# A change to a kernel

A Trainium2 kernel in raw Bass. Each change is traced through the code before it is run; then its result is given, and at the end why.

## The inputs

From the reference program:

~~~python
kernel_name = 'mk_flamingo_gated_d1_seqx_r2_c97a7b'
~~~

The reference program's inputs, by name, type and shape:

~~~text
x: float32 [8, 224, 512]
ctx_1024: float32 [8, 750, 512]
mask_Bx1xSxS2_ik0: int32 [8, 1, 224, 750]
g_xattn: float32 [1]
g_ffn: float32 [1]
L0_xattn_W_q: float32 [512, 512]
L0_xattn_W_k: float32 [512, 512]
L0_xattn_W_v: float32 [512, 512]
L0_xattn_W_o: float32 [512, 512]
L0_ffn_gate_w: float32 [8, 512]
L0_ffn_w_gate: float32 [8, 2048, 512]
L0_ffn_w_up: float32 [8, 2048, 512]
L0_ffn_w_down: float32 [8, 512, 2048]
~~~

## The kernel

This version passes the check below. Parts that the changes do not touch are left out, as marked.

~~~python
# ... lines 1 to 4 stand in the diff
F32R = mybir.dt.float32r
BF16 = mybir.dt.bfloat16
I32 = mybir.dt.int32
U32 = mybir.dt.uint32
ALU = mybir.AluOpType
ACT = mybir.ActivationFunctionType
AX_X = mybir.AxisListType.X
ds = bass.ds
B, S, D = 8, 224, 512
S2 = 750
H, DK = 16, 32
E, I = 8, 2048
TOPK = S // E * 2
P = 128
DC = D // P
QP, QC = 112, S // 112
KP, KC = 125, S2 // 125
KN = 376
SK = 2 * KN
HG, NG = 4, H // 4
VH = 8
VT = KC // 2
PAIR = 2 * S
SCALE = float(DK) ** -0.5
EPS = 1e-5
MASKED = -(2.0 ** 100)
SLOTS = B * TOPK
RP, RG = 2 * TOPK, B // 2
IC = I // P
UNIT = 2 * DC * P
GU, DU = IC, IC // 2
NU = GU + DU
# ... lines 37 to 42 stand in the diff
C_SEL = C_SIN + S
C_EVEN = C_SEL + RG * E
C_ODD = C_EVEN + 1
C_BASE = C_ODD + 1
C_END = C_BASE + 1
BE = B * E
ROTATE = [(d + DK // 2) % DK for d in range(DK)]
# ... lines 50 to 55 stand in the diff
    xn_rows = nc.dram_tensor("xn_rows", (B * S, D), F32, kind="Internal").ap()
    out_rows = out.rearrange("b s d -> (b s) d")
    with ExitStack() as top:
        def sem(name):
            return top.enter_context(nc.semaphore(name))
        def sb(stack, name, shape, dt=F32):
            return stack.enter_context(nc.sbuf_tensor(name, shape, dt))
        def ps(stack, name, shape, dt=F32):
            return stack.enter_context(nc.psum_tensor(name, shape, dt))
        cst = sb(top, "cst", [P, C_END])
        ident = cst[:, C_ID:C_ID + P]
        cos, sin = cst[:, C_COS:C_COS + S], cst[:, C_SIN:C_SIN + S]
# ... lines 68 to 95 stand in the diff
        wsplit_hi, wsplit_lo, pads_set = sem("wsplit_hi"), sem("wsplit_lo"), sem("pads_set")
        ctx_in = [sem(f"ctx_in{j}") for j in range(2)]
        ctx_hi, ctx_lo = sem("ctx_hi"), [sem(f"ctx_lo{j}") for j in range(2)]
        k_made, v_made = sem("k_made"), [sem(f"v_made{j}") for j in range(2)]
        k_free = [sem(f"k_free{j}") for j in range(2)]
# ... lines 101 to 108 stand in the diff
            return NG * i + NG // 2 * j + g // 2
        def following(i, j):
            return (i, 1) if j == 0 else (i + 1, 0)
        with nc.Block() as block:
# ... lines 113 to 120 stand in the diff
                    sp.dma_start(c_raw[j][:], ctxT[ds(2 * i + j, 1)].rearrange("o p c n -> p (o c) n")).then_inc(ctx_in[j], 16)
                def store_k(i, j, g):
                    hold(klo_done[g % 2], turn(i, j, g) + 1)
                    sp.dma_start(kd[ds(2 * i + j, 1), g].rearrange("o h p n -> p (o h) n"), k_split[g % 2][:].bitcast(F32)).then_inc(k_stored[g % 2], 16)
                def store_v(i, j, k):
                    hold(v_copied, 2 * KC * i + KC * j + VT * k + VT)
                    chunks = slice(VT * k, VT * k + VT)
                    sp.dma_start(vd[ds(2 * i + j, 1)].rearrange("o a p (c n) -> p (o a) c n", c=KC)[:, :, chunks],
                                 v_out[:, :, chunks]).then_inc(v_stored[k], 16)
                def pair(i, last):
# ... lines 131 to 141 stand in the diff
                sp.dma_start(wraw[:, 1], wv).then_inc(wv_in, 16)
# ... lines 143 to 157 stand in the diff
                pool.dma_start(cst[:], consts).then_inc(consts_in, 16)
# ... lines 159 to 164 stand in the diff
                    if k == 0:
                        act.wait_ge(wk_in[c], 16)
                    elif c == 0:
                        act.wait_ge(wv_in, 16)
                    nc.scalar.activation(w_hi[:, k, c], wraw[:, k, c], ACT.Copy).then_inc(wsplit_hi, 1)
                def high_ctx(i, j, c):
# ... lines 171 to 175 left out
                    nc.scalar.activation(c_hi[j][:, c, 0:S2], c_raw[j][:, c, :], ACT.Copy).then_inc(ctx_hi, 1)
                def high_k(i, j, g):
                    act.wait_ge(ksum_done, group(i, j, g) + 1)
                    after(act, k_stored[g % 2], 16 * turn(i, j, g))
                    nc.scalar.activation(k_split[g % 2][:, 0], k_cos[g % 2][:], ACT.Copy).then_inc(khi_done, 1)
                def copy_v(i, j, c):
# ... lines 182 to 189 stand in the diff
                            copy_v(i, j, g)
# ... lines 191 to 196 stand in the diff
                    high_w(0, c)
                    high_ctx(0, 0, c)
# ... lines 199 to 201 left out
                nc.scalar.activation(gains[:], graw[:], ACT.Tanh).then_inc(gains_done, 1)
# ... lines 203 to 207 left out
            def _(dve):
# ... lines 209 to 219 left out
                def rotate(i, j, g, between):
                    n, s = group(i, j, g), g % 2
                    raw = k_ps[s][:, :, 0:KN]
# ... lines 223 to 227 left out
                    nc.vector.stream_shuffle(halves(k_rot[s][:]), raw, ROTATE).then_inc(krot_done, 1)
                    nc.vector.tensor_tensor(halves(k_cos[s][:]), raw, halves(cos), ALU.mult).then_inc(k_free[s], 1)
                    dve.wait_ge(krot_done, n + 1)
                    nc.vector.tensor_tensor(k_rot[s][:], k_rot[s][:], sin, ALU.mult).then_inc(ksin_done, 1)
                    between()
# ... lines 233 to 245 stand in the diff
                    low_ctx(0, 0, c)
                for c in range(DC):
# ... lines 248 to 253 stand in the diff
            @block.tensor
            def _(pe):
                pe.wait_ge(pads_set, 2)
                def keys(i, j, g, first):
                    after(pe, k_free[g % 2], turn(i, j, g))
                    w = slice(g * P, g * P + P)
                    for n in range(2):
                        cols = slice(n * KN, n * KN + KN)
                        o = k_ps[g % 2][:, n, 0:KN]
                        for c in range(DC):
                            if first and n == 0:
                                pe.wait_ge(wsplit_lo, c + 1)
                            if g == 0 and n == 0:
                                pe.wait_ge(ctx_lo[j], DC * i + c + 1)
                            nc.tensor.matmul(o, w_hi[:, 0, c, w], c_hi[j][:, c, cols], start=(c == 0), stop=False)
                            nc.tensor.matmul(o, w_hi[:, 0, c, w], c_lo[j][:, c, cols], start=False, stop=False)
# ... lines 270 to 329 stand in the diff
        flags_sb = sb(st, "flags_sb", [QP, 2, 4, QC])
        lg, ex = sb(st, "lg", [QP, QC, E]), sb(st, "ex", [QP, QC, E])
        aff = sb(st, "aff", [QP, QC, B, E])
        lmax, lsum = sb(st, "lmax", [QP, QC]), sb(st, "lsum", [QP, QC])
        aff8 = [sb(st, f"aff8_{j}", [BE, S]) for j in range(2)]
        top_v, top_i = sb(st, "top_v", [BE, TOPK]), sb(st, "top_i", [BE, TOPK], U32)
# ... lines 336 to 359 stand in the diff
        lsub_done, lexp_done, aff_done = sem("lsub_done"), sem("lexp_done"), sem("aff_done")
        x2o_done, rows_stored, out_stored = sem("x2o_done"), sem("rows_stored"), sem("out_stored")
        def tile_of(b, h, pc):
            return NT * b + KC // 2 * h + pc
# ... lines 364 to 372 left out
        def quad_emptied(b, q):
            tiles = [tile_of(b, HG * q, 0) + i for i in range(HG * (KC // 2))]
            last = {emptied(n)[0].name: emptied(n) for n in tiles}
# ... lines 376 to 381 left out
        with nc.Block() as block:
            @block.sync
            def _(sp):
                def hold(s_, v_):
                    if v_ > 0:
                        sp.wait_ge(s_, v_)
                        sp.nop(nofuse=True)
                def load_k(b, h):
                    hold(m_made, NS * b + QC * (h + 2 - KSLOTS))
                    g, k, s = h // HG, h % HG, h % KSLOTS
                    for r, part in ((0, 0), (1, 1), (2, 0)):
                        sp.dma_start(ks[r * WAYS:r * WAYS + WAYS, s:s + 2].bitcast(F32),
                                     kd[ds(b, 1), k:k + 2, part, g * DK:g * DK + DK].rearrange("o g d n -> d (o g) n")).then_inc(ks_in[s // 2], 16)
                def load_v(b, a):
                    hold(pv_done, NG * (b - 1) + VH // HG * (a + 1))
                    sp.dma_start(vs[a][:].rearrange("p c n -> p (c n)"),
                                 vd[ds(b, 1), a].rearrange("o p n -> p (o n)")).then_inc(vs_in[a], 16)
                def load_x(b):
                    hold(xn_done, QC * b)
                    sp.dma_start(x_t[:], x[ds(b, 1)].rearrange("o p c n -> p (o c) n")).then_inc(x_in, 16)
                def load_mq(b):
                    hold(mq_done, b)
                    sp.dma_start(mq_raw[:], maskq[ds(b, 1)].rearrange("o p c n -> p (o c) n")).then_inc(mq_in, 16)
                def load_res(b):
                    hold(rest_free, R_USES * b + 1)
# ... lines 407 to 425 stand in the diff
                            load_x(b + 2)
                        if t == 0 and not first:
                            load_res(b - 1)
                        if t == 2 and not last:
# ... lines 430 to 439 left out
            def _(pool):
                def hold(s_, v_):
                    if v_ > 0:
                        pool.wait_ge(s_, v_)
                        pool.nop(nofuse=True)
                def stack_q(b, g):
                    hold(qlo_done, b + 1)
                    hold(m_made, NS * (b - 1) + QC * (g * HG + HG))
                    for r, part in ((0, q_hi), (1, q_hi), (2, q_lo)):
                        pool.dma_start(qs[r * WAYS:r * WAYS + WAYS, g * HG:g * HG + HG, :].bitcast(F32),
                                     part[g * DK:g * DK + DK].bitcast(F32)).then_inc(qs_in[g], 16)
                def root(b, which, before):
                    hold(mv_done[which], b + 1)
                    hold(rstd_done[which], b)
                    nc.gpsimd.tensor_scalar(var[:, which], mv[:, which, :, 1], EPS, None, ALU.add).then_inc(var_done, 1)
                    hold(var_done, before + 1)
                    nc.gpsimd.tensor_tensor(rstd[:, which], var[:, which], minus_half[:], ALU.pow).then_inc(rstd_done[which], 1)
                def sines(b, n):
                    hold(qrot_done, 2 * b + n + 1)
                    rot = q_rot[:, 2 * n:2 * n + 2]
                    nc.gpsimd.tensor_tensor(rot, rot, sin[:, None, 0:S].broadcast_to((P, 2, S)), ALU.mult).then_inc(qsin_done, 1)
                def spread_parts(b, q):
                    hold(parts_done, NG * b + q + 1)
                    hold(r_made, NG * b + q - 1)
                    nc.gpsimd.tensor_copy(spread[:, q % 2].rearrange("p c (r d) -> p (c r) d", r=HG),
                                          parts[:, q % 2, :, None].broadcast_to((QP, QC * HG, DK))).then_inc(spread_done, 1)
                def store_out(b):
                    hold(x2o_done, QC * b + QC)
                    pool.dma_start(out[ds(b, 1)].rearrange("o (c p) n -> p (o c) n", c=QC), x2o[:]).then_inc(out_stored, 16)
                def store_rows(b):
                    hold(xn2_done, QC * b + QC)
# ... lines 471 to 485 stand in the diff
                            spread_parts(b, t // HG)
                        if not last:
                            if t in (3, 4):
                                sines(b + 1, t - 3)
# ... lines 490 to 513 left out
            def _(act):
# ... lines 515 to 518 left out
                def x_columns(b, n):
                    copy_rows(n, ahead_free, ((ahead_made, F_USES * b + F_XT + n + 1), (rest_free, R_USES * (b - 2) + 1)))
                def x2_columns(b, n):
                    copy_rows(n, rest_free, ((rest_made, R_USES * b + R_XNT + n + 1),))
                def high_q(b):
                    act.wait_ge(qsum_done, b + 1)
                    for g in range(NG):
                        after(act, qs_in[g], 48 * b)
                    nc.scalar.activation(q_hi[:], q_cos[:], ACT.Copy).then_inc(qhi_done, 1)
# ... lines 528 to 534 left out
                def empty(b, h, pc):
# ... lines 536 to 538 left out
                    nc.scalar.activation(e_t[h % (2 * HG)][:, pc], t_ps[tile_of(b, h, pc) % 2][0:KP, 0:PAIR], ACT.Copy).then_inc(t_act, 1)
                def copy_parts(b, q):
                    act.wait_ge(r_made, NG * b + q + 1)
                    nc.scalar.activation(c_r[:], o_ps[:, S:PAIR], ACT.Copy).then_inc(r_copied, 1)
                def logit_exp(b):
# ... lines 544 to 552 stand in the diff
                def body(b, j, first, last):
                    for t in range(H):
                        def next_exp(qc):
                            if t + XLEAD < H:
# ... lines 557 to 586 left out
            def _(dve):
                def hold(s_, v_):
                    if v_ > 0:
                        dve.wait_ge(s_, v_)
                        dve.nop(nofuse=True)
# ... lines 592 to 596 left out
                def moments(b, which, src):
                    for c in range(QC):
                        ins = nc.vector.bn_stats(stats[:, c], src[:, c])
                    done(ins, ahead_step if which == 0 else rest_step, b + 1, alone=True)
                    for c in range(QC):
                        ins = nc.vector.bn_aggr(mv[:, which, c], stats[:, c])
                    ins.then_inc(mv_done[which], 1)
                def norm(b, which, src, dst, s_):
                    dve.wait_ge(rstd_done[which], b + 1)
                    dve.wait_ge(mv_done[which], b + 1)
                    for c in range(QC):
# ... lines 608 to 614 stand in the diff
                def mask_scores(b, h, qc):
                    if h == 0:
                        dve.wait_ge(mq_done, b + 1)
                    dve.wait_ge(m_made, NS * b + QC * h + qc + 1)
                    hold(t_made, tile_of(b, h - SR, KC // 2 - 1) + 1)
                    nc.vector.tensor_tensor_reduce(sm[:, h % SR, qc].rearrange("p (a n) -> p a n", a=2), m_ps[qc][0:QP, :, 0:KN],
                                                   mq[:, qc].rearrange("p (a n) -> p a n", a=2), -SCALE, 3e38, ALU.add, ALU.min,
                                                   least[:, h % KSLOTS, qc:qc + 1]).then_inc(masked[qc], 1)
# ... lines 623 to 638 left out
                def turn_q(b, n):
                    rot, turned = q_rot[:, 2 * n:2 * n + 2], q_cos[:, 2 * n:2 * n + 2]
                    raw = w_ps[:, 0:2 * S].rearrange("p (c s) -> p c s", c=2)
                    after(dve, qhi_done, b)
                    after(dve, qlo_done, b)
                    dve.wait_ge(ahead_made, F_USES * b + F_Q + n + 1)
                    dve.nop(nofuse=True)
                    nc.vector.stream_shuffle(rot, raw, ROTATE).then_inc(qrot_done, 1)
                    nc.vector.tensor_tensor(turned, raw, cos[:, None, 0:S].broadcast_to((P, 2, S)), ALU.mult).then_inc(ahead_free, 1)
                def add_q(b):
                    dve.wait_ge(ahead_free, F_USES * b + F_USES)
                    dve.wait_ge(qsin_done, 2 * b + 2)
                    nc.vector.tensor_tensor(q_cos[:], q_cos[:], q_rot[:], ALU.add).then_inc(qsum_done, 1)
                def low_q(b):
                    dve.wait_ge(qhi_done, b + 1)
                    nc.vector.tensor_tensor(q_lo[:], q_cos[:], q_hi[:], ALU.subtract).then_inc(qlo_done, 1)
# ... lines 655 to 692 left out
                def rounds():
# ... lines 694 to 701 left out
                    for k, col in enumerate((C_EVEN, C_ODD)):
                        half = cst[0:BE, col:col + 1]
                        nc.vector.tensor_scalar(gate_all[:, k], top_v[:], half, None, ALU.mult)
                        nc.vector.tensor_scalar(row_all[:, k], top_i[:], cst[0:BE, C_BASE:C_BASE + 1], half, ALU.add, ALU.mult)
# ... lines 706 to 725 stand in the diff
                    moments(b, 0, x_t)
                def next_norm(b):
                    dve.wait_ge(ahead_made, F_USES * b)
                    norm(b, 0, x_t, xn, xn_done)
# ... lines 730 to 793 left out
            def _(pe):
# ... lines 795 to 800 left out
                def turn_x(b, n):
                    if n == 0:
                        pe.wait_ge(rest_free, 1 if b < 2 else R_USES * (b - 2) + 1)
                    else:
                        pe.wait_ge(ahead_free, F_USES * b + F_XT + n)
                    pe.wait_ge(xn_done, QC * (b + 1))
                    turn(xn, n, ahead_made)
# ... lines 808 to 831 left out
                def logits(b):
                    pe.wait_ge(rest_free, R_USES * b + R_LOGIT + 1)
                    for qc in range(QC):
                        for c in range(DC):
                            mm = nc.tensor.matmul(w_ps[0:QP, qc * E:qc * E + E],
# ... lines 837 to 839 left out
                def turn_affinity():
                    pe.wait_ge(rest_free, R_USES * B + 1)
                    pe.wait_ge(aff_done, QC * B)
                    for qc in range(QC):
                        mm = nc.tensor.transpose(w_ps[0:BE, qc * QP:qc * QP + QP], aff[:, qc].rearrange("p b e -> p (b e)"), ident[0:QP, 0:QP])
                    mm.then_inc(rest_made, 1)
                def scores(b, h, qc):
# ... lines 847 to 851 left out
                    for n in range(2):
                        mm = nc.tensor.matmul(m_ps[qc][0:QP, n, 0:KN], qs[:, h, qc * QP:qc * QP + QP],
                                              ks[:, h % KSLOTS, n * KN:n * KN + KN], start=True, stop=True)
                    mm.then_inc(m_made, 1)
                def turn_rows(b, h, pc):
# ... lines 857 to 862 left out
                    for k in range(2):
                        c = 2 * pc + k
                        for qc in range(QC):
                            a = k * S + qc * QP
                            mm = nc.tensor.transpose(t_ps[n % 2][0:KP, a:a + QP], sm[:, h % SR, qc, c * KP:c * KP + KP], ident[0:QP, 0:QP])
                    mm.then_inc(t_made, 1)
                def turn_parts(b, q):
                    after(pe, cx_done, NG * b + q)
                    pe.wait_ge(spread_done, NG * b + q + 1)
                    for qc in range(QC):
                        mm = nc.tensor.transpose(o_ps[:, S + qc * QP:S + qc * QP + QP], spread[:, q % 2, qc], ident[0:QP, 0:QP])
                    mm.then_inc(r_made, 1)
                def values(b, q, part):
                    a, quad = q // 2, q % 2
                    if part == 0:
# ... lines 878 to 880 left out
                        for s_, v_ in quad_emptied(b, q):
                            pe.wait_ge(s_, v_)
                    for c in range(VPART * part, VPART * part + VPART):
                        for r in range(HG):
                            h = HG * q + r
                            v = slice((h % VH) * DK, (h % VH) * DK + DK)
                            mm = nc.tensor.matmul(o_ps[r * WAYS:r * WAYS + WAYS, 0:S], vs[a][:, c, v],
                                                  e_t[h % (2 * HG)][:, c // 2, c % 2 * S:c % 2 * S + S], start=(c == 0), stop=(c == KC - 1))
# ... lines 889 to 900 stand in the diff
                    pe.wait_ge(att_in, 32)
                def body(b, j, first, last):
                    for t in range(H):
# ... lines 904 to 992 left out
                def hold(s_, v_):
                    sp.wait_ge(s_, v_)
                    sp.nop(nofuse=True)
# ... lines 996 to 1007 left out
                def hold(s_, v_):
                    if not (isinstance(v_, int) and v_ <= 0):
                        pool.wait_ge(s_, v_)
                        pool.nop(nofuse=True)
# ... lines 1012 to 1201 left out
    consts = np.zeros((P, C_END), f)
# ... lines 1203 to 1207 left out
    rotations = np.zeros((P, 2, SK), f)
# ... lines 1209 to 1214 left out
    consts[be, C_BASE] = be // E * S
# ... lines 1216 to 1218 left out
    wv = arr(L0_xattn_W_v).reshape(H, DK, D)[turns].reshape(D, D)
    wo = arr(L0_xattn_W_o).T.reshape(H, DK, D)[turns].reshape(NG, HG, DK, D).transpose(1, 2, 0, 3).reshape(P, NG, D)
    ctxT = arr(ctx_1024).transpose(0, 2, 1).reshape(B, DC, P, S2).transpose(0, 2, 1, 3)
    mask = arr(mask_Bx1xSxS2_ik0).reshape(B, S, S2)
    maskq = mask.reshape(B, QC, QP, S2).transpose(0, 2, 1, 3)
# ... lines 1224 to 1242 left out
~~~

## The check

Each version is built for the chip and then run in the instruction-level simulator with its race detector on. The run must end, and the outputs must be finite and agree with the reference within bounds. A version can fail by a data race, a semaphore race, a deadlock, NaN or inf, wrong values, a read of memory that it has not written, or a refusal by the build. The simulator fills memory that was never written with NaN and refuses most reads of bytes that still belong to an earlier tile.

## Change 1, to the kernel above

~~~diff
--- before.py
+++ after.py
@@ -1,4 +1,5 @@
 from contextlib import ExitStack
+from dataclasses import dataclass
 import concourse.bass as bass
 from concourse import mybir
 F32 = mybir.dt.float32
@@ -37,6 +38,9 @@
 NRAW = 4
 LEAD = 3
 WAYS = 32
+KSLOTS = 2 * HG
+VBANKS = 3
+E_OVER = HG + 1
 C_ID = 0
 C_COS = C_ID + P
 C_SIN = C_COS + S
@@ -50,6 +54,50 @@
 def after(eng, sem, value):
     if not (isinstance(value, int) and value <= 0):
         eng.wait_ge(sem, value)
+F_XT, F_Q, F_USES = 0, 2, 4
+@dataclass
+class Both:
+    wraw: object
+    v_out: object
+    k_split: list
+    e_t: list
+    c_raw: list
+    ks: object
+    mq_first: object
+    q_hi: object
+    q_lo: object
+    x_t: object
+    xn: object
+    xT: object
+    q_rot: object
+    q_cos: object
+    qs: object
+    mq: object
+    stats: object
+    mv: object
+    var: object
+    rstd: object
+    minus_half: object
+    wq: object
+    wq_in: object
+    x_in: object
+    mq_done: object
+    ahead_step: object
+    mv_done: list
+    var_done: object
+    rstd_done: list
+    xn_done: object
+    ahead_made: object
+    ahead_free: object
+    qrot_done: object
+    qsin_done: object
+    qsum_done: object
+    qhi_done: object
+    qlo_done: object
+    qs_in: list
+    ks_in: list
+    k_stored: list
+    v_stored: list
 def program(nc, ctxT, x, maskq, wk, wv, wq, wo, gatew, gx, gf, wstream, consts, rotations, out):
     kd = nc.dram_tensor("k_split", (B, NG, 2, P, SK), F32, kind="Internal").ap()
     vd = nc.dram_tensor("v_rows", (B, 2, KP, KC * VH * DK), F32, kind="Internal").ap()
@@ -68,28 +116,56 @@
         gate_all = sb(top, "gate_all", [BE, 2, TOPK])
         row_all = sb(top, "row_all", [BE, 2, TOPK])
         gains = sb(top, "gains", [P, 2])
-        wq_sb, wq_in = sb(top, "wq_sb", [P, DC, D]), sem("wq_in")
-        project_context(nc, sem, sb, ps, ctxT, wk, wv, wq, wq_sb, wq_in, gx, gf, consts, rotations, kd, vd, cst, gains)
-        attend(nc, sem, sb, ps, x, maskq, wq_sb, wq_in, wo, gatew, kd, vd, xn_rows, out, cst, ident,
-               cos, sin, gains, gate_all, row_all)
+        with ExitStack() as mid:
+            with ExitStack() as early:
+                wraw = sb(early, "wraw", [P, 2, DC, D])
+            with ExitStack() as early:
+                v_out = sb(early, "v_out", [KP, 2, KC, VH * DK])
+                k_split = [sb(early, f"k_split{j}", [P, 2, SK], F32R) for j in range(2)]
+            e_t = [sb(mid, f"e_t{j}", [KP, KC // 2, PAIR]) for j in range(E_OVER)]
+            with ExitStack() as early:
+                c_raw = [sb(early, f"c_raw{j}", [P, DC, S2]) for j in range(2)]
+            ks = sb(mid, "ks", [3 * WAYS, KSLOTS, SK], F32R)
+            with ExitStack() as early:
+                mq_first = sb(early, "mq_first", [QP, QC, S2], I32)
+            q_hi, q_lo = sb(mid, "q_hi", [P, NG, S], F32R), sb(mid, "q_lo", [P, NG, S], F32R)
+            both = Both(
+                wraw=wraw, v_out=v_out, k_split=k_split, e_t=e_t, c_raw=c_raw, ks=ks, mq_first=mq_first, q_hi=q_hi, q_lo=q_lo,
+                x_t=sb(mid, "x_t", [QP, QC, D]), xn=sb(mid, "xn", [QP, QC, D]), xT=sb(mid, "xT", [P, 2, 2 * S]),
+                q_rot=sb(mid, "q_rot", [P, NG, S]), q_cos=sb(mid, "q_cos", [P, NG, S]),
+                qs=sb(mid, "qs", [3 * WAYS, H, S], F32R), mq=sb(mid, "mq", [QP, QC, SK]),
+                stats=sb(mid, "stats", [QP, QC, 6]), mv=sb(mid, "mv", [QP, 2, QC, 2]), var=sb(mid, "var", [QP, 2, QC]),
+                rstd=sb(mid, "rstd", [QP, 2, QC]), minus_half=sb(mid, "minus_half", [QP, QC]), wq=sb(mid, "wq_sb", [P, DC, D]),
+                wq_in=sem("wq_in"), x_in=sem("x_in"), mq_done=sem("mq_done"),
+                ahead_step=sem("ahead_step"), mv_done=[sem(f"mv_done{j}") for j in range(2)], var_done=sem("var_done"),
+                rstd_done=[sem(f"rstd_done{j}") for j in range(2)], xn_done=sem("xn_done"), ahead_made=sem("ahead_made"),
+                ahead_free=sem("ahead_free"), qrot_done=sem("qrot_done"), qsin_done=sem("qsin_done"), qsum_done=sem("qsum_done"),
+                qhi_done=sem("qhi_done"), qlo_done=sem("qlo_done"), qs_in=[sem(f"qs_in{j}") for j in range(NG)],
+                ks_in=[sem(f"ks_in{j}") for j in range(KSLOTS // 2)], k_stored=[sem(f"k_stored{j}") for j in range(2)],
+                v_stored=[sem(f"v_stored{k}") for k in range(KC // VT)])
+            project_context(nc, sem, sb, ps, both, ctxT, wk, wv, wq, x, maskq, gx, gf, consts, rotations, kd, vd, cst, gains)
+            attend(nc, sem, sb, ps, both, x, maskq, wo, gatew, kd, vd, xn_rows, out, cst, ident,
+                   cos, sin, gains, gate_all, row_all)
         experts(nc, sem, sb, ps, wstream, xn_rows, out_rows, cst, ident, gains, gate_all, row_all)
-def project_context(nc, sem, sb, ps, ctxT, wk, wv, wq, wq_sb, wq_in, gx, gf, consts, rotations, kd, vd, cst, gains):
+def project_context(nc, sem, sb, ps, both, ctxT, wk, wv, wq, x, maskq, gx, gf, consts, rotations, kd, vd, cst, gains):
     with ExitStack() as st:
-        wraw = sb(st, "wraw", [P, 2, DC, D])
+        wraw, c_raw, k_split, v_out = both.wraw, both.c_raw, both.k_split, both.v_out
         w_hi = sb(st, "w_hi", [P, 2, DC, D], F32R)
         w_lo = sb(st, "w_lo", [P, 2, DC, D], F32R)
         graw = sb(st, "graw", [P, 2])
         rot = sb(st, "rot", [P, 2, SK])
         cos, sin = rot[:, 0], rot[:, 1]
-        c_raw = [sb(st, f"c_raw{j}", [P, DC, S2]) for j in range(2)]
         c_hi = [sb(st, f"c_hi{j}", [P, DC, SK], F32R) for j in range(2)]
         c_lo = [sb(st, f"c_lo{j}", [P, DC, SK], F32R) for j in range(2)]
         k_cos = [sb(st, f"k_cos{j}", [P, SK]) for j in range(2)]
         k_rot = [sb(st, f"k_rot{j}", [P, SK]) for j in range(2)]
-        k_split = [sb(st, f"k_split{j}", [P, 2, SK], F32R) for j in range(2)]
-        v_out = sb(st, "v_out", [KP, 2, KC, VH * DK])
+        x_t, xn, xT, q_rot, q_cos, q_hi, q_lo, qs, mq = (both.x_t, both.xn, both.xT, both.q_rot, both.q_cos, both.q_hi, both.q_lo,
+                                                         both.qs, both.mq)
+        stats, mv, var, rstd, minus_half, wq_sb = both.stats, both.mv, both.var, both.rstd, both.minus_half, both.wq
+        ident, q_cosines, q_sines = cst[:, C_ID:C_ID + P], cst[:, C_COS:C_COS + S], cst[:, C_SIN:C_SIN + S]
         k_ps = [ps(st, f"k_ps{j}", [P, 2, 512]) for j in range(2)]
-        v_ps = [ps(st, f"v_ps{j}", [P, 512]) for j in range(4)]
+        v_ps = [ps(st, f"v_ps{j}", [P, 512]) for j in range(VBANKS)]
+        q_ps = ps(st, "q_ps", [P, 512])
         wk_in, wv_in = [sem(f"wk_in{c}") for c in range(DC)], sem("wv_in")
         ctx0_in = [sem(f"ctx0_in{c}") for c in range(DC)]
         consts_in, gains_in, gains_done = sem("consts_in"), sem("gains_in"), sem("gains_done")
@@ -101,8 +177,11 @@
         krot_done, ksin_done, ksum_done = sem("krot_done"), sem("ksin_done"), sem("ksum_done")
         khi_done, klo_done = sem("khi_done"), [sem(f"klo_done{j}") for j in range(2)]
         v_copied = sem("v_copied")
-        k_stored = [sem(f"k_stored{j}") for j in range(2)]
-        v_stored = [sem(f"v_stored{k}") for k in range(KC // VT)]
+        k_stored, v_stored = both.k_stored, both.v_stored
+        wq_in, x_in, mq_done, mq0_in, fill_set = both.wq_in, both.x_in, both.mq_done, sem("mq0_in"), sem("fill_set")
+        ahead_step, mv_done, var_done, rstd_done, xn_done = both.ahead_step, both.mv_done, both.var_done, both.rstd_done, both.xn_done
+        ahead_made, ahead_free, qrot_done, qsin_done = both.ahead_made, both.ahead_free, both.qrot_done, both.qsin_done
+        qsum_done, qhi_done, qlo_done, qs_in, ks_in = both.qsum_done, both.qhi_done, both.qlo_done, both.qs_in, both.ks_in
         def group(i, j, g):
             return 2 * NG * i + NG * j + g
         def turn(i, j, g):
@@ -113,8 +192,9 @@
             @block.sync
             def _(sp):
                 def hold(s_, v_):
-                    sp.wait_ge(s_, v_)
-                    sp.nop(nofuse=True)
+                    if not (isinstance(v_, int) and v_ <= 0):
+                        sp.wait_ge(s_, v_)
+                        sp.nop(nofuse=True)
                 def load_ctx(i, j):
                     if not (isinstance(i, int) and i == 0):
                         hold(ctx_lo[j], DC * i)
@@ -131,11 +211,23 @@
                     for j in range(2):
                         if not last:
                             load_ctx(i + 1, j)
+                        elif j == 1:
+                            for h in (2, 4, 6):
+                                load_k(h)
                         for g in range(NG):
                             if g == VT - 1:
                                 store_v(i, j, 0)
                             store_k(i, j, g)
                         store_v(i, j, 1)
+                def load_x(b):
+                    hold(xn_done, QC * b)
+                    sp.dma_start(x_t[:], x[b:b + 1].rearrange("o p c n -> p (o c) n")).then_inc(x_in, 16)
+                def load_k(h):
+                    for j in range(2 if h else 1):
+                        hold(ctx_lo[j], DC * B // 2)
+                    for r, part in ((0, 0), (1, 1), (2, 0)):
+                        sp.dma_start(both.ks[r * WAYS:r * WAYS + WAYS, h:h + 2].bitcast(F32),
+                                     kd[0:1, h % HG:h % HG + 2, part, h // HG * DK:h // HG * DK + DK].rearrange("o g d n -> d (o g) n")).then_inc(ks_in[h // 2], 16)
                 for c in range(DC):
                     sp.dma_start(wraw[:, 0, c], wk[:, c]).then_inc(wk_in[c], 16)
                     sp.dma_start(c_raw[0][:, c], ctxT[0, :, c]).then_inc(ctx0_in[c], 16)
@@ -143,15 +235,16 @@
                 load_ctx(0, 1)
                 sp.dma_start(graw[:, 0:1], gx).then_inc(gains_in, 16)
                 sp.dma_start(graw[:, 1:2], gf).then_inc(gains_in, 16)
+                load_x(0)
                 pair(0, False)
+                sp.dma_start(wq_sb[:], wq).then_inc(wq_in, 16)
                 with sp.Fori(1, B // 2 - 1) as i:
                     pair(i, False)
-                sp.dma_start(wq_sb[:], wq).then_inc(wq_in, 16)
+                for s in range(2):
+                    hold(k_stored[s], 16 * NG // 2)
+                load_x(1)
+                load_k(0)
                 pair(B // 2 - 1, True)
-                for s in range(2):
-                    sp.wait_ge(k_stored[s], 16 * B * NG // 2)
-                for k in range(KC // VT):
-                    sp.wait_ge(v_stored[k], 16 * B)
             @block.gpsimd
             def _(pool):
                 pool.dma_start(rot[:], rotations).then_inc(consts_in, 16)
@@ -159,6 +252,34 @@
                 for j in range(2):
                     nc.gpsimd.memset(c_hi[j][:, :, S2:SK].bitcast(F32), 0.0)
                     nc.gpsimd.memset(c_lo[j][:, :, S2:SK].bitcast(F32), 0.0).then_inc(pads_set, 1)
+                nc.gpsimd.memset(minus_half[:], -0.5).then_inc(fill_set, 1)
+                nc.gpsimd.memset(mq[:, :, S2:SK], MASKED).then_inc(fill_set, 1)
+                def hold(s_, v_):
+                    pool.wait_ge(s_, v_)
+                    pool.nop(nofuse=True)
+                def root(b):
+                    hold(mv_done[0], b + 1)
+                    if b:
+                        hold(rstd_done[0], b)
+                    nc.gpsimd.tensor_scalar(var[:, 0], mv[:, 0, :, 1], EPS, None, ALU.add).then_inc(var_done, 1)
+                    hold(var_done, b + 1)
+                    nc.gpsimd.tensor_tensor(rstd[:, 0], var[:, 0], minus_half[:], ALU.pow).then_inc(rstd_done[0], 1)
+                hold(fill_set, 2)
+                root(0)
+                hold(consts_in, 32)
+                for n in range(2):
+                    hold(qrot_done, n + 1)
+                    half = q_rot[:, 2 * n:2 * n + 2]
+                    nc.gpsimd.tensor_tensor(half, half, q_sines[:, None, 0:S].broadcast_to((P, 2, S)), ALU.mult).then_inc(qsin_done, 1)
+                root(1)
+                hold(qlo_done, 1)
+                for g in range(NG):
+                    for r, part in ((0, q_hi), (1, q_hi), (2, q_lo)):
+                        pool.dma_start(qs[r * WAYS:r * WAYS + WAYS, g * HG:g * HG + HG, :].bitcast(F32),
+                                       part[g * DK:g * DK + DK].bitcast(F32)).then_inc(qs_in[g], 16)
+                for g in range(NG):
+                    hold(qs_in[g], 48)
+                pool.dma_start(both.mq_first[:], maskq[0:1].rearrange("o p c n -> p (o c) n")).then_inc(mq0_in, 16)
             @block.scalar
             def _(act):
                 def high_w(k, c):
@@ -182,8 +303,14 @@
                     act.wait_ge(v_made[j], KC * i + c + 1)
                     if c % VT == 0:
                         after(act, v_stored[c // VT], 16 * (2 * i + j))
-                    nc.scalar.activation(v_out[:, :, c], v_ps[(KC * j + c) % 4][0:KP, :].rearrange("p (a n) -> p a n", a=2),
+                    nc.scalar.activation(v_out[:, :, c], v_ps[(KC * j + c) % VBANKS][0:KP, :].rearrange("p (a n) -> p a n", a=2),
                                          ACT.Copy).then_inc(v_copied, 1)
+                def x_columns(n):
+                    act.wait_ge(ahead_made, F_XT + n + 1)
+                    nc.scalar.activation(xT[:, n], q_ps[:, 0:2 * S], ACT.Copy).then_inc(ahead_free, 1)
+                def high_q():
+                    act.wait_ge(qsum_done, 1)
+                    nc.scalar.activation(q_hi[:], q_cos[:], ACT.Copy).then_inc(qhi_done, 1)
                 def pair(i, last):
                     for j in range(2):
                         for g in range(NG):
@@ -191,6 +318,10 @@
                             high_k(i, j, g)
                             if not (last and j):
                                 high_ctx(*following(i, j), g)
+                            if last and j == 0 and g in (0, 1):
+                                x_columns(g)
+                            if last and j == 1 and g == 1:
+                                high_q()
                         for c in range(NG, KC):
                             copy_v(i, j, c)
                 for c in range(DC):
@@ -233,13 +364,60 @@
                     dve.wait_ge(k_free[s], turn(i, j, g) + 1)
                     dve.wait_ge(ksin_done, n + 1)
                     nc.vector.tensor_tensor(k_cos[s][:], k_cos[s][:], k_rot[s][:], ALU.add).then_inc(ksum_done, 1)
+                def moments(b):
+                    dve.wait_ge(x_in, 16 * (b + 1))
+                    if b:
+                        dve.wait_ge(xn_done, QC * b)
+                    for c in range(QC):
+                        ins = nc.vector.bn_stats(stats[:, c], x_t[:, c])
+                    ins.then_inc(ahead_step, 1)
+                    dve.wait_ge(ahead_step, b + 1)
+                    dve.nop(nofuse=True)
+                    for c in range(QC):
+                        ins = nc.vector.bn_aggr(mv[:, 0, c], stats[:, c])
+                    ins.then_inc(mv_done[0], 1)
+                def norm(b):
+                    if b:
+                        dve.wait_ge(ahead_made, F_USES * b)
+                    dve.wait_ge(rstd_done[0], b + 1)
+                    dve.wait_ge(mv_done[0], b + 1)
+                    for c in range(QC):
+                        nc.vector.tensor_scalar(xn[:, c], x_t[:, c], mv[:, 0, c, 0:1], rstd[:, 0, c:c + 1],
+                                                ALU.subtract, ALU.mult).then_inc(xn_done, 1)
+                def turn_q(n):
+                    raw = q_ps[:, 0:2 * S].rearrange("p (c s) -> p c s", c=2)
+                    dve.wait_ge(ahead_made, F_Q + n + 1)
+                    dve.nop(nofuse=True)
+                    nc.vector.stream_shuffle(q_rot[:, 2 * n:2 * n + 2], raw, ROTATE).then_inc(qrot_done, 1)
+                    nc.vector.tensor_tensor(q_cos[:, 2 * n:2 * n + 2], raw, q_cosines[:, None, 0:S].broadcast_to((P, 2, S)),
+                                            ALU.mult).then_inc(ahead_free, 1)
+                def add_q():
+                    dve.wait_ge(ahead_free, F_USES)
+                    dve.wait_ge(qsin_done, 2)
+                    nc.vector.tensor_tensor(q_cos[:], q_cos[:], q_rot[:], ALU.add).then_inc(qsum_done, 1)
+                def low_q():
+                    dve.wait_ge(qhi_done, 1)
+                    nc.vector.tensor_tensor(q_lo[:], q_cos[:], q_hi[:], ALU.subtract).then_inc(qlo_done, 1)
+                def mask_queries():
+                    dve.wait_ge(mq0_in, 16)
+                    dve.wait_ge(fill_set, 2)
+                    nc.vector.tensor_scalar(mq[:, :, 0:S2], both.mq_first[:], 0, MASKED, ALU.is_equal, ALU.mult).then_inc(mq_done, 1)
                 def pair(i, last):
                     for j in range(2):
                         for g in range(NG):
                             rotate(i, j, g, lambda: low_k(i, j, g - 1) if g else None)
                             if not (last and j):
                                 low_ctx(*following(i, j), g)
+                            if last and j == 0 and g == 2:
+                                turn_q(0)
+                            if last and j == 1:
+                                (add_q, low_q, lambda: norm(1), lambda: None)[g]()
                         low_k(i, j, NG - 1)
+                        if last and j == 0:
+                            turn_q(1)
+                            moments(1)
+                    if last:
+                        mask_queries()
                 dve.wait_ge(pads_set, 2)
                 for c in range(DC):
                     low_w(0, c)
@@ -248,6 +426,8 @@
                     low_w(1, c)
                 dve.wait_ge(consts_in, 32)
                 pair(0, False)
+                moments(0)
+                norm(0)
                 with dve.Fori(1, B // 2 - 1) as i:
                     pair(i, False)
                 pair(B // 2 - 1, True)
@@ -270,60 +450,78 @@
                             mm = nc.tensor.matmul(o, w_lo[:, 0, c, w], c_hi[j][:, c, cols], start=False, stop=(c == DC - 1))
                     mm.then_inc(k_made, 1)
                 def values(i, j, k):
-                    after(pe, v_copied, 2 * KC * i + KC * j + k - 3)
+                    after(pe, v_copied, 2 * KC * i + KC * j + k + 1 - VBANKS)
                     rows = slice(k * KP, k * KP + KP)
-                    o = v_ps[(KC * j + k) % 4][0:KP, :]
+                    o = v_ps[(KC * j + k) % VBANKS][0:KP, :]
                     for c in range(DC):
                         nc.tensor.matmul(o, c_hi[j][:, c, rows], w_hi[:, 1, c, :], start=(c == 0), stop=False)
                         nc.tensor.matmul(o, c_hi[j][:, c, rows], w_lo[:, 1, c, :], start=False, stop=False)
                         mm = nc.tensor.matmul(o, c_lo[j][:, c, rows], w_hi[:, 1, c, :], start=False, stop=(c == DC - 1))
                     mm.then_inc(v_made[j], 1)
-                def pair(i, first):
+                def turn_x(n):
+                    if n == 0:
+                        pe.wait_ge(xn_done, QC)
+                    else:
+                        pe.wait_ge(ahead_free, F_XT + n)
+                    for c in range(2 * n, 2 * n + 2):
+                        for qc in range(QC):
+                            a = c % 2 * S + qc * QP
+                            mm = nc.tensor.transpose(q_ps[:, a:a + QP], xn[:, qc, c * P:c * P + P], ident[0:QP, 0:QP])
+                    mm.then_inc(ahead_made, 1)
+                def project_q(n):
+                    pe.wait_ge(ahead_free, F_Q + n)
+                    if n == 0:
+                        pe.wait_ge(wq_in, 16)
+                    for g in range(2 * n, 2 * n + 2):
+                        for c in range(DC):
+                            mm = nc.tensor.matmul(q_ps[:, g % 2 * S:g % 2 * S + S], wq_sb[:, c, g * P:g * P + P],
+                                                  xT[:, c // 2, c % 2 * S:c % 2 * S + S], start=(c == 0), stop=(c == DC - 1))
+                    mm.then_inc(ahead_made, 1)
+                def pair(i, first, last):
                     for j in range(2):
                         for g in range(NG):
                             keys(i, j, g, first and j == 0 and g == 0)
                             if first and j == 0 and g == 0:
                                 pe.wait_ge(wsplit_lo, 2 * DC)
                             values(i, j, g)
+                            if last and j == 0:
+                                if g < 2:
+                                    turn_x(g)
+                                else:
+                                    project_q(g - 2)
                         for k in range(NG, KC):
                             values(i, j, k)
-                pair(0, True)
-                with pe.Fori(1, B // 2) as i:
-                    pair(i, False)
+                pair(0, True, False)
+                with pe.Fori(1, B // 2 - 1) as i:
+                    pair(i, False, False)
+                pair(B // 2 - 1, False, True)
 NS = H * QC
 NT = H * KC // 2
-KSLOTS = 2 * HG
 SR = 4
 MLEAD = 3
 VPART = KC // (HG - 1)
 XLEAD = 2
 DVE_TILES = {0: (0, 1, 2), 1: (1,), 2: (1,), 6: (1, 2), 7: (0, 1), 8: (0,), 10: (2,), 11: (1,), 12: (1,), 13: (0,), 14: (0,), 15: (1,)}
 DVE_ALL = sum(len(pcs) for pcs in DVE_TILES.values())
-F_XT, F_Q, F_USES = 0, 2, 4
 R_Y, R_XNT, R_LOGIT, R_USES = 0, 2, 4, 5
 ROUNDS = TOPK // 8
 def head_of(turn):
     return HG * (turn % HG) + turn // HG
-def attend(nc, sem, sb, ps, x, maskq, wq_sb, wq_in, wo, gatew, kd, vd, xn_rows, out, cst, ident,
+def attend(nc, sem, sb, ps, both, x, maskq, wo, gatew, kd, vd, xn_rows, out, cst, ident,
            cos, sin, gains, gate_all, row_all):
     with ExitStack() as st:
         wo_sb = sb(st, "wo_sb", [P, DC, D])
         gw_sb = sb(st, "gw_sb", [P, DC, E])
-        ks = sb(st, "ks", [3 * WAYS, KSLOTS, SK], F32R)
-        qs = sb(st, "qs", [3 * WAYS, H, S], F32R)
+        ks, qs, mq, x_t, xn, xT = both.ks, both.qs, both.mq, both.x_t, both.xn, both.xT
+        q_rot, q_cos, q_hi, q_lo = both.q_rot, both.q_cos, both.q_hi, both.q_lo
+        stats, mv, var, rstd, minus_half, wq_sb = both.stats, both.mv, both.var, both.rstd, both.minus_half, both.wq
         vs = [sb(st, f"vs{j}", [KP, KC, VH * DK]) for j in range(2)]
-        mq_raw, mq = sb(st, "mq_raw", [QP, QC, S2], I32), sb(st, "mq", [QP, QC, SK])
-        x_t, x_res = sb(st, "x_t", [QP, QC, D]), sb(st, "x_res", [QP, QC, D])
-        stats, mv, rstd = sb(st, "stats", [QP, QC, 6]), sb(st, "mv", [QP, 2, QC, 2]), sb(st, "rstd", [QP, 2, QC])
-        var, minus_half = sb(st, "var", [QP, 2, QC]), sb(st, "minus_half", [QP, QC])
-        xn = sb(st, "xn", [QP, QC, D])
-        xT = sb(st, "xT", [P, 2, 2 * S])
-        q_rot, q_cos = sb(st, "q_rot", [P, NG, S]), sb(st, "q_cos", [P, NG, S])
-        q_hi, q_lo = sb(st, "q_hi", [P, NG, S], F32R), sb(st, "q_lo", [P, NG, S], F32R)
+        mq_raw = sb(st, "mq_raw", [QP, QC, S2], I32)
+        x_res = sb(st, "x_res", [QP, QC, D])
         sm = sb(st, "sm", [QP, SR, QC, SK])
         least, sums = sb(st, "least", [QP, KSLOTS, QC]), sb(st, "sums", [QP, 2, QC, HG])
         parts, spread = sb(st, "parts", [QP, 2, QC * HG]), sb(st, "spread", [QP, 2, QC, P])
-        e_t = [sb(st, f"e_t{j}", [KP, KC // 2, PAIR]) for j in range(2 * HG)]
+        e_t = both.e_t + [sb(st, f"e_t{j}", [KP, KC // 2, PAIR]) for j in range(E_OVER, 2 * HG)]
         c_r, cx = sb(st, "c_r", [P, S]), sb(st, "cx", [P, NG, S])
         x2 = x_res
         x2o, xn2 = sb(st, "x2o", [QP, QC, D]), sb(st, "xn2", [QP, QC, D])
@@ -336,24 +534,18 @@
         m_ps = [ps(st, f"m_ps{j}", [P, 2, 512]) for j in range(QC)]
         t_ps = [ps(st, f"t_ps{j}", [P, 512]) for j in range(2)]
         o_ps, w_ps = ps(st, "o_ps", [P, 512]), ps(st, "w_ps", [P, 512])
-        att_in, fill_set = sem("att_in"), sem("fill_set")
-        x_in, mq_in, xres_in = sem("x_in"), sem("mq_in"), sem("xres_in")
-        mq_done = sem("mq_done")
-        ks_in = [sem(f"ks_in{j}") for j in range(KSLOTS // 2)]
-        vs_in = [sem(f"vs_in{j}") for j in range(2)]
-        qs_in = [sem(f"qs_in{j}") for j in range(NG)]
-        ahead_step, rest_step, flag_step = sem("ahead_step"), sem("rest_step"), sem("flag_step")
-        soft_step = sem("soft_step")
-        mv_done = [sem(f"mv_done{j}") for j in range(2)]
-        var_done, rstd_done = sem("var_done"), [sem(f"rstd_done{j}") for j in range(2)]
-        xn_done, xn2_done = sem("xn_done"), sem("xn2_done")
+        k_stored, v_stored = both.k_stored, both.v_stored
+        x_in, mq_done, mq_in = both.x_in, both.mq_done, sem("mq_in")
+        ahead_step, mv_done, var_done, rstd_done, xn_done = both.ahead_step, both.mv_done, both.var_done, both.rstd_done, both.xn_done
+        ahead_made, ahead_free, qrot_done, qsin_done = both.ahead_made, both.ahead_free, both.qrot_done, both.qsin_done
+        qsum_done, qhi_done, qlo_done, qs_in, ks_in = both.qsum_done, both.qhi_done, both.qlo_done, both.qs_in, both.ks_in
+        att_in, xres_in, vs_in = sem("att_in"), sem("xres_in"), [sem(f"vs_in{j}") for j in range(2)]
+        rest_step, flag_step, soft_step = sem("rest_step"), sem("flag_step"), sem("soft_step")
+        xn2_done = sem("xn2_done")
         m_made, masked = sem("m_made"), [sem(f"masked{j}") for j in range(QC)]
         exp_done = [sem(f"exp_done{j}") for j in range(QC)]
         t_made, t_act, t_dve = sem("t_made"), sem("t_act"), sem("t_dve")
-        ahead_made, ahead_free = sem("ahead_made"), sem("ahead_free")
         rest_made, rest_free = sem("rest_made"), sem("rest_free")
-        qrot_done, qsin_done, qsum_done = sem("qrot_done"), sem("qsin_done"), sem("qsum_done")
-        qhi_done, qlo_done = sem("qhi_done"), sem("qlo_done")
         parts_done, spread_done = sem("parts_done"), sem("spread_done")
         r_made, r_copied = sem("r_made"), sem("r_copied")
         pv_done, cx_done = sem("pv_done"), sem("cx_done")
@@ -407,19 +599,18 @@
                     hold(x2o_done, QC * b)
                     sp.dma_start(x_res[:], x[ds(b, 1)].rearrange("o p c n -> p (o c) n")).then_inc(xres_in, 16)
                 def start():
-                    load_x(0)
-                    load_mq(0)
-                    load_k(0, 0)
-                    load_k(0, 2)
-                    load_k(0, 4)
+                    for k in range(KC // VT):
+                        hold(v_stored[k], 16 * B)
                     load_v(0, 0)
                     sp.dma_start(wo_sb[:], wo).then_inc(att_in, 16)
                     sp.dma_start(gw_sb[:], gatew).then_inc(att_in, 16)
-                    load_x(1)
+                    for k in range(2):
+                        hold(k_stored[k], 16 * B * NG // 2)
                 def body(b, j, first, last):
                     for t in range(0, H, 2):
                         if t + 6 < H:
-                            load_k(b, t + 6)
+                            if not first or t + 6 >= KSLOTS:
+                                load_k(b, t + 6)
                         elif not last:
                             load_k(b + 1, t + 6 - H)
                         if t == 0 and not last:
@@ -471,15 +662,7 @@
                     pool.dma_start(xn_rows.rearrange("(b c p) n -> b p c n", b=B, c=QC)[ds(b, 1)].rearrange("o p c n -> p (o c) n"),
                                    xn2[:]).then_inc(rows_stored, 16)
                 def start():
-                    nc.gpsimd.memset(minus_half[:], -0.5).then_inc(fill_set, 1)
-                    nc.gpsimd.memset(mq[:, :, S2:SK], MASKED).then_inc(fill_set, 1)
-                    hold(fill_set, 2)
-                    root(0, 0, 0)
-                    for n in range(2):
-                        sines(0, n)
-                    for g in range(NG):
-                        stack_q(0, g)
-                    root(1, 0, 1)
+                    pass
                 def body(b, j, first, last):
                     for t in range(H):
                         if t % HG == HG - 1:
@@ -544,9 +727,10 @@
                     act.wait_ge(lsub_done, b + 1)
                     nc.scalar.activation(ex[:], lg[:], ACT.Exp).then_inc(lexp_done, 1)
                 def start():
-                    for n in range(2):
-                        x_columns(0, n)
-                    high_q(0)
+                    for k in range(KC // VT):
+                        act.wait_ge(v_stored[k], 16 * B)
+                    for k in range(2):
+                        act.wait_ge(k_stored[k], 16 * B * NG // 2)
                     for h in range(XLEAD):
                         for qc in range(QC):
                             exp(0, h, qc)
@@ -608,7 +792,7 @@
                         nc.vector.tensor_scalar(dst[:, c], src[:, c], mv[:, which, c, 0:1], rstd[:, which, c:c + 1],
                                                 ALU.subtract, ALU.mult).then_inc(s_, 1)
                 def mask_queries(b):
-                    dve.wait_ge(mq_in, 16 * b + 16)
+                    dve.wait_ge(mq_in, 16 * b)
                     for qc in range(QC):
                         after(dve, masked[qc], H * b)
                     nc.vector.tensor_scalar(mq[:, :, 0:S2], mq_raw[:], 0, MASKED, ALU.is_equal, ALU.mult).then_inc(mq_done, 1)
@@ -706,20 +890,13 @@
                 SOFT = 4
                 def start():
                     nc.vector.memset(flags_sb[:], 0.0).then_inc(rest_free, 1)
-                    dve.wait_ge(x_in, 16)
-                    moments(0, 0, x_t)
-                    norm(0, 0, x_t, xn, xn_done)
-                    for n in range(2):
-                        turn_q(0, n)
-                    add_q(0)
-                    low_q(0)
-                    dve.wait_ge(fill_set, 2)
-                    mask_queries(0)
                     for h in range(MLEAD):
                         for qc in range(QC):
                             mask_scores(0, h, qc)
-                    next_moments(1)
-                    next_norm(1)
+                    for k in range(KC // VT):
+                        dve.wait_ge(v_stored[k], 16 * B)
+                    for k in range(2):
+                        dve.wait_ge(k_stored[k], 16 * B * NG // 2)
                 def next_moments(b):
                     dve.wait_ge(x_in, 16 * (b + 1))
                     dve.wait_ge(xn_done, QC * b)
@@ -889,12 +1066,6 @@
                     if part == HG - 2:
                         mm.then_inc(pv_done, 1)
                 def start():
-                    for n in range(2):
-                        turn_x(0, n)
-                    pe.wait_ge(wq_in, 16)
-                    for n in range(2):
-                        for k in range(2):
-                            project_q(0, n, k)
                     for h in range(MLEAD):
                         for qc in range(QC):
                             scores(0, h, qc)
~~~

### Trace

1. The hunks, in order.
- Constants: `KSLOTS`, `VBANKS = 3`, `E_OVER = 5`; dataclass `Both`; `F_*` moved up.
- `program`: nested `early`/`mid` stacks overlay wraw, v_out + k_split and e_t; c_raw and ks; mq_first and q_hi/q_lo.
- `project_context`: takes these buffers, adds `q_ps`, leaves 3 v_ps banks.
- sync: load_x(0), load_x(1) and load_k for heads 0 to 7 enter; the final stored waits leave.
- gpsimd: fills, root, sines, qs stacking, mask load.
- scalar: x_columns, high_q. vector: moments, norm, turn_q, add_q, low_q, mask_queries.
- tensor: v_ps modulo 3, turn_x, project_q, last pair peeled.
- `attend`: shared names, shorter starts, stored waits, `mq_in` target now `16 * b`.

2. Overlay offsets, in bytes per partition from the start of mid. wraw is 2·4·512·4 = 16384, at 0 to 16384. v_out is 12288 at 0; k_split is 2 × 6016, ending at 24320. Five e_t of 5376 end at 26880. c_raw is 2 × 12000 at 26880 to 50880. ks is 8 × 3008 = 24064, ending at 50944. mq_first is 6000 at 50944; q_hi and q_lo are 2 × 3584, ending at 58112.

3. SBUF total in project_context. Top: cst 611·4 = 2444, gate_all and row_all 896, gains 8; about 3392 with 32-byte rounding. Mid: 58112 + x_t 4096 + xn 4096 + xT, q_rot, q_cos 10752 + qs 14336 + mq 6016 + wq 8192 = 105600, plus about 192 for small ones, 105792. Inner: w_hi and w_lo 32768, graw 32, rot 6016, c_hi and c_lo 48128, k_cos and k_rot 12032, together 98976. Sum 208160, against about 208 KiB in the Trainium skill's SBUF page. It fits by about 4,700. In attend the inner stack is about 88832, so the sum is about 198016.

4. PSUM: k_ps 2 × 2 banks, v_ps 3, q_ps 1, exactly 8. Tile t uses bank t % 3; 12 tiles a pair is a multiple of 3, so the index without i is consistent. The wait is `k + 1 - VBANKS`: tile 3 needs v_copied 1, tile 12 needs 10, tile 95 needs 93. Each is the copy of tile t−3.

5. Can v_out or k_split[0] overwrite wraw while it is still read? PE waits `wsplit_lo, 2 * DC` before the first values, and copy_v waits v_made. The scalar queue has copy_v(0,0,0) ahead of high_k(0,0,0), so both follow every high and low split of wraw. low_k is behind ordered k work. Closed.

6. Can ks loads hit live c_raw? load_k(0) writes 26880 to 32896, inside c_raw[0], and holds ctx_lo[0] ≥ 16: the four low splits of i = 0..3, the last being low_ctx(3,0,3) in pair 2. load_k(2) reaches 38912, past c_raw[1]'s start at 38880, and holds both counters at 16. Heads 4 and 6 end at 50944, where mq_first only begins.

7. Is kd batch 0 in DRAM by then? `hold(k_stored[s], 16 * NG // 2)` asks 32. Batch 0 stores two groups per slot. High_k waits `16 * turn` before rewriting the slot, so a slot's stores are serial and 32 means the first two landed. The reader is the waiting queue itself, which satisfies the DMA page's requirement of a completion wait.

8. Last pair, j = 0. PE g=0: turn_x(0) needs xn_done 2, from norm(0) after pair 0. Scalar x_columns(0) needs ahead_made 1. PE g=1: ahead_free 1; scalar then gives 2. PE g=2: project_q(0) needs ahead_free 2 and wq_in 16, issued after pair 0; ahead_made 3. Vector g=2: turn_q(0) needs 3 and gives ahead_free 3. PE g=3: project_q(1) needs 3, gives ahead_made 4. Vector then does low_k and turn_q(1). No cycle: PE g=2 needs only rotate g=0, and rotate g=2 needs PE g=2's keys and, through low_k, scalar's high_k at g=1. Every q_ps rewrite follows the previous reader, so no bank clash.

9. moments(1) needs x_in 32. load_x(1) is issued before sync's pair 3, holding xn_done 2. root(1) holds mv_done 2 and rstd_done 1; mv_done 2 follows vector's wait on xn_done 2, so norm(0) no longer reads rstd. var_done reaches 2, as attend's later roots expect.

10. j = 1: add_q needs ahead_free 4 and qsin_done 2; gpsimd does both sines before root(1). Scalar high_q at g=1 follows high_k(3,1,1), whose ksum comes from rotate, ahead of low_q on vector. norm(1) at g=2 needs ahead_made 4 and rstd_done 2. All are reachable.

11. mq_first against q_hi/q_lo: gpsimd holds all four `qs_in[g]` at 48, three DMAs each, before the mask load. That load lands over operands fully copied out. mask_queries waits mq0_in 16 and fill_set 2. The next high_q is in the following block, behind vector's mask read and qsum_done 2.

12. Do the removed stored waits expose anything? The outstanding stores read v_out and k_split, under e_t[0..4]. Scalar's start waits v_stored 128 and k_stored 256 before any empty; vector waits the same before its body. 16·8 and 16·8·4/2 agree. Sync holds v_stored before load_v(0,0) and k_stored before body loads of kd. The memory of attend's inner stack lies over w_hi and its neighbours, not over stored sources.

13. Head loads in attend: the first body skips t+6 = 6 and resumes at 8, holding m_made 4. Heads 0 to 7 came in project_context with the same slices and 48 per ks_in. The load in body 0, for batch 1, is the first on mq_in, so 16·b = 16 fits. Both attend scores' opening lines and part of the bodies are left out; nothing visible changes their counts.

14. Constants: ident is read by PE after xn_done 2, which vector gives only after consts_in 32. Gpsimd waits 32 itself. minus_half and the mq pad are covered by fill_set 2. Gpsimd touches SBUF only. Every field of `Both` is supplied.

15. Weighing: no fault was found. The riskiest access is load_k(2), crossing from c_raw[0] into c_raw[1], closed by the `hold(ctx_lo[j], DC * B // 2)` loop over both. Residual doubt lies in the use of handles after their stack closed and the margin of about 4,700 bytes. The forecast is that the version passes.

Verdict before the run: it passes the check (chance of passing: 82 in 100).

### Result

The version passed the check. It also gave the right result on a Trainium2 chip.

## Why change 1 passed

A near version failed with a data race:

~~~text
RaceCondition: Single-core race (core 0)
READ(c_raw1) without proper synchronization with prior op WRITE(ks) that updates ks_in1 to 16, but this READ only waited on ks_in1 >= 0. The prior op is SDMA packets on HWDGE queue of SP (qSPDynamicHW) engines 0,1,2,3,4,5,6,7,8,9,10,11,12,13,14,15 (#60 on engine 0).
Prior Instruction I-259 :  SP DMACopy out=[dt.float32@ks_set+1504:[[6016, 32], [752, 2], [1, 752]]] in=[dt.float32@k_split_set+385024:[[752, 32], [192512, 2], [1, 752]]] queue=qSPDynamicHW mode=Copy oob_is_err=True cce_op=AluOpType.bypass single_packet=False ant_dge_precooked=True  update:S[ks_in1]+=16
[cut]
~~~

From that version to this one (the hunks that bear on the fault; 7 others are left out):

~~~diff
--- before.py
+++ after.py
@@ -214,4 +212,7 @@
                         if not last:
                             load_ctx(i + 1, j)
+                        elif j == 1:
+                            for h in (2, 4, 6):
+                                load_k(h)
                         for g in range(NG):
                             if g == VT - 1:
@@ -223,5 +224,6 @@
                     sp.dma_start(x_t[:], x[b:b + 1].rearrange("o p c n -> p (o c) n")).then_inc(x_in, 16)
                 def load_k(h):
-                    hold(ctx_lo[h // HG], DC * B // 2)
+                    for j in range(2 if h else 1):
+                        hold(ctx_lo[j], DC * B // 2)
                     for r, part in ((0, 0), (1, 1), (2, 0)):
                         sp.dma_start(both.ks[r * WAYS:r * WAYS + WAYS, h:h + 2].bitcast(F32),
@@ -242,9 +244,6 @@
                     hold(k_stored[s], 16 * NG // 2)
                 load_x(1)
-                for h in (0, 2):
-                    load_k(h)
+                load_k(0)
                 pair(B // 2 - 1, True)
-                for h in (4, 6):
-                    load_k(h)
             @block.gpsimd
             def _(pool):
~~~

The tightest place is `ks` laid over `c_raw`. In bytes per partition, `c_raw[0]` starts at 26880 and `c_raw[1]` at 38880. Each `ks` slot is 3008, so `load_k(2)` writes 32896 to 38912 and takes the first 32 bytes of `c_raw[1]`.

The near version held only `ctx_lo[h // HG]`, which is `ctx_lo[0]` for h = 2, and issued that load before `pair(B // 2 - 1, True)`. There the splits of context (3, 1) still read `c_raw[1]`. The message fits: the write is `ks_set+1504` (1504 × 4 = 6016 bytes, slot 2), it updates `ks_in1`, and the read is of `c_raw1`. The reader is cut; likely it is a high or low split of that context.

Here `for j in range(2 if h else 1):` with `hold(ctx_lo[j], DC * B // 2)` asks 16 of both counters. The load also moves under `elif j == 1:`. Vector reaches 16 on `ctx_lo[1]` in `low_ctx(3, 1, 3)` during j = 0, so the hold can be met. `load_k(0)` ends at 32896, inside `c_raw[0]`, and needs only `ctx_lo[0]`. The deciding rule, from the code and the message, is that a write into overlaid bytes must be ordered after the last reader of those bytes in every buffer they cover.

The trace in hindsight. The forecast was right. Step 6 decided it: it found 38912 against 38880 and the hold on both counters, the very bytes of the near version's race.

Step 4 is false in "tile 95 needs 93". Four pairs of 12 make 48 tiles, so the last is tile 47, which needs `v_copied` 45. The rule it illustrates, the copy of tile t−3, still holds.

Step 8 is false in "PE g=2 needs only rotate g=0". `keys` needs that, but `project_q(0)` needs `ahead_free` 2 from `x_columns(1)`, which follows `high_k(3, 0, 1)` and so rotate g = 1. There is still no cycle, since rotate g = 1 comes before `turn_q(0)` on vector.

Step 13 rested on left-out body lines for the place of the first `mq_in` load and the opening of `scores`. Step 12 leans on them for the rest of the bodies. The pass settles both doubts of step 15: handles used after their stack closed, and the margin of about 4,700 bytes.

To carry over. When a buffer is allocated over several dead ones, compute each load's byte range against every old buffer's start, and check that the load waits for the last reader of each one touched, even for a 32-byte overlap.
